# Spreading the group-0 attention output projection over two trips of the TensorE image loop

A Trainium2 kernel in raw Bass, reviewed for correctness before it was run.

## The reference

~~~python
import numpy as np
import jax
import jax.numpy as jnp
def _softmax(x, axis=-1):
    return jax.nn.softmax(x, axis=axis)
def _gelu(x):
    return jax.nn.gelu(x, approximate=True)
def _silu(x):
    return jax.nn.silu(x)
def _sigmoid(x):
    return jax.nn.sigmoid(x)
def _layernorm(x, axis=-1, eps=1e-05):
    m = jnp.mean(x, axis=axis, keepdims=True)
    v = jnp.var(x, axis=axis, keepdims=True)
    return (x - m) / jnp.sqrt(v + eps)
def _scatter_add(tgt, idx, src, axis=0):
    return tgt.at[idx].add(src)
def _segment_sum(src, seg, n):
    return jax.ops.segment_sum(src, seg, n)
kernel_name = 'mk_vit_tower_d1_tok_img768_r4_52b52c'
def setup_inputs(seed: int=0):
    np.random.seed(seed)
    _w = jnp.asarray
    def _rec_inputs():
        import jax
        import jax.numpy as jnp
        _rk = jax.random.key(seed)
        x = -0.00016672 + 0.999947 * jax.random.normal(jax.random.fold_in(_rk, 1), (16, 96, 96, 3), jnp.float32)
        return x
    x = _rec_inputs()
    def _L0_tok_setup():
        import jax, jax.numpy as jnp
        import numpy as np
        PATCH = 16
        def _patchify(images, p):
            B, H, W, C = images.shape
            gh, gw = (H // p, W // p)
            x = images.reshape(B, gh, p, gw, p, C)
            x = x.transpose(0, 1, 3, 2, 4, 5)
            return x.reshape(B, gh * gw, p * p * C)
        key = jax.random.key(seed)
        k1, k2, k3 = jax.random.split(key, 3)
        B, H, C, p, D = (64, 96, 3, PATCH, 192)
        N = (H // p) ** 2
        images = jax.random.normal(k1, (B, H, H, C), dtype=jnp.float32)
        W_proj = jax.random.normal(k2, (p * p * C, D), dtype=jnp.float32) * (1.0 / np.sqrt(p * p * C))
        b_proj = jnp.zeros((D,), dtype=jnp.float32)
        pos_table = jax.random.normal(k3, (N, D), dtype=jnp.float32) * 0.02
        return {'images': images, 'W_proj': W_proj, 'b_proj': b_proj, 'pos_table': pos_table}
    _L0_tok_all = _L0_tok_setup()
    _L0_tok_in = {k: v for k, v in _L0_tok_all.items() if k in ('W_proj', 'b_proj', 'pos_table')}
    del _L0_tok_all
    def _L0_attn_setup():
        import jax, jax.numpy as jnp
        import numpy as np
        H = 12
        def _attn(q, k, v):
            D = q.shape[-1]
            scores = jnp.einsum('bhnd,bhmd->bhnm', q, k) / jnp.sqrt(jnp.asarray(D, q.dtype))
            p = jax.nn.softmax(scores, axis=-1)
            return jnp.einsum('bhnm,bhmd->bhnd', p, v)
        key = jax.random.key(seed)
        ks = jax.random.split(key, 5)
        B, N, C = (2, 512, 192)
        s = 0.02
        return {'x': jax.random.normal(ks[0], (B, N, C), jnp.float32), 'Wq': jax.random.normal(ks[1], (C, 2 * C), jnp.float32) * s, 'Wk': jax.random.normal(ks[2], (C, 2 * C), jnp.float32) * s, 'Wv': jax.random.normal(ks[3], (C, C), jnp.float32) * s, 'lambda_p': jnp.zeros((H, 1, 1), jnp.float32), 'Wo': jax.random.normal(ks[4], (C, C), jnp.float32) * s, 'bo': jnp.zeros((C,), jnp.float32)}
    _L0_attn_all = _L0_attn_setup()
    _L0_attn_in = {k: v for k, v in _L0_attn_all.items() if k in ('Wq', 'Wk', 'Wv', 'lambda_p', 'Wo', 'bo')}
    del _L0_attn_all
    def _L0_ffn_setup():
        import jax, jax.numpy as jnp
        import numpy as np
        B, T, C, H, E, TOPK, DR = (2, 512, 192, 768, 8, 2, 24)
        def _normalize(v, axis=-1, eps=1e-12):
            return v / jnp.maximum(jnp.linalg.norm(v, axis=axis, keepdims=True), eps)
        key = jax.random.key(seed)
        ks = jax.random.split(key, 16)
        std = 0.02
        n = lambda k, shape, s=std: (s * jax.random.normal(k, shape)).astype(jnp.float32)
        emb = jax.random.normal(ks[3], (E, DR), dtype=jnp.float32)
        emb = emb / (jnp.linalg.norm(emb, axis=-1, keepdims=True) + 1e-08)
        return {'x': jax.random.normal(ks[0], (B, T, C), dtype=jnp.float32), 'router_w': n(ks[1], (E, C)), 'probe_w': n(ks[2], (DR, C)), 'router_emb': emb, 'fatigue': jnp.zeros((E,), jnp.float32), 'energy': jnp.ones((E,), jnp.float32), 'w_fast1': n(ks[4], (E, C, H)), 'w_slow1': n(ks[5], (E, C, H)), 'h_fast1': n(ks[6], (E, C, H), 0.005), 'm_gate1': jax.random.uniform(ks[7], (E,), dtype=jnp.float32), 'b1': jnp.zeros((E, H), jnp.float32), 'w_fast2': n(ks[8], (E, H, C)), 'w_slow2': n(ks[9], (E, H, C)), 'h_fast2': n(ks[10], (E, H, C), 0.005), 'm_gate2': jax.random.uniform(ks[11], (E,), dtype=jnp.float32), 'b2': jnp.zeros((E, C), jnp.float32)}
    _L0_ffn_all = _L0_ffn_setup()
    _L0_ffn_in = {k: v for k, v in _L0_ffn_all.items() if k in ('router_w', 'probe_w', 'router_emb', 'fatigue', 'energy', 'w_fast1', 'w_slow1', 'h_fast1', 'm_gate1', 'b1', 'w_fast2', 'w_slow2', 'h_fast2', 'm_gate2', 'b2')}
    del _L0_ffn_all
    return {'x': x, 'L0_tok_W_proj': _L0_tok_in['W_proj'], 'L0_tok_b_proj': _L0_tok_in['b_proj'], 'L0_tok_pos_table': _L0_tok_in['pos_table'], 'L0_attn_Wq': _L0_attn_in['Wq'], 'L0_attn_Wk': _L0_attn_in['Wk'], 'L0_attn_Wv': _L0_attn_in['Wv'], 'L0_attn_lambda_p': _L0_attn_in['lambda_p'], 'L0_attn_Wo': _L0_attn_in['Wo'], 'L0_attn_bo': _L0_attn_in['bo'], 'L0_ffn_router_w': _L0_ffn_in['router_w'], 'L0_ffn_probe_w': _L0_ffn_in['probe_w'], 'L0_ffn_router_emb': _L0_ffn_in['router_emb'], 'L0_ffn_fatigue': _L0_ffn_in['fatigue'], 'L0_ffn_energy': _L0_ffn_in['energy'], 'L0_ffn_w_fast1': _L0_ffn_in['w_fast1'], 'L0_ffn_w_slow1': _L0_ffn_in['w_slow1'], 'L0_ffn_h_fast1': _L0_ffn_in['h_fast1'], 'L0_ffn_m_gate1': _L0_ffn_in['m_gate1'], 'L0_ffn_b1': _L0_ffn_in['b1'], 'L0_ffn_w_fast2': _L0_ffn_in['w_fast2'], 'L0_ffn_w_slow2': _L0_ffn_in['w_slow2'], 'L0_ffn_h_fast2': _L0_ffn_in['h_fast2'], 'L0_ffn_m_gate2': _L0_ffn_in['m_gate2'], 'L0_ffn_b2': _L0_ffn_in['b2']}
def reference(x, L0_tok_W_proj, L0_tok_b_proj, L0_tok_pos_table, L0_attn_Wq, L0_attn_Wk, L0_attn_Wv, L0_attn_lambda_p, L0_attn_Wo, L0_attn_bo, L0_ffn_router_w, L0_ffn_probe_w, L0_ffn_router_emb, L0_ffn_fatigue, L0_ffn_energy, L0_ffn_w_fast1, L0_ffn_w_slow1, L0_ffn_h_fast1, L0_ffn_m_gate1, L0_ffn_b1, L0_ffn_w_fast2, L0_ffn_w_slow2, L0_ffn_h_fast2, L0_ffn_m_gate2, L0_ffn_b2):
    import jax
    import jax.numpy as jnp
    def _L0_tok_ref(images, W_proj, b_proj, pos_table):
        import jax, jax.numpy as jnp
        import numpy as np
        PATCH = 16
        def _patchify(images, p):
            B, H, W, C = images.shape
            gh, gw = (H // p, W // p)
            x = images.reshape(B, gh, p, gw, p, C)
            x = x.transpose(0, 1, 3, 2, 4, 5)
            return x.reshape(B, gh * gw, p * p * C)
        patches = _patchify(images, PATCH)
        emb = jnp.einsum('bnk,kd->bnd', patches, W_proj) + b_proj
        return emb + pos_table[None, :, :]
    def _L0_attn_ref(x, Wq, Wk, Wv, lambda_p, Wo, bo):
        import jax, jax.numpy as jnp
        import numpy as np
        H = 12
        def _attn(q, k, v):
            D = q.shape[-1]
            scores = jnp.einsum('bhnd,bhmd->bhnm', q, k) / jnp.sqrt(jnp.asarray(D, q.dtype))
            p = jax.nn.softmax(scores, axis=-1)
            return jnp.einsum('bhnm,bhmd->bhnd', p, v)
        B, N, C = x.shape
        D = C // H
        q = (x @ Wq).reshape(B, N, 2, H, D).transpose(2, 0, 3, 1, 4)
        k = (x @ Wk).reshape(B, N, 2, H, D).transpose(2, 0, 3, 1, 4)
        v = (x @ Wv).reshape(B, N, H, D).transpose(0, 2, 1, 3)
        out1 = _attn(q[0], k[0], v)
        out2 = _attn(q[1], k[1], v)
        lam = jnp.exp(lambda_p)
        out = out1 - lam * out2
        out = out.transpose(0, 2, 1, 3).reshape(B, N, C)
        return out @ Wo + bo
    def _L0_ffn_ref(x, router_w, probe_w, router_emb, fatigue, energy, w_fast1, w_slow1, h_fast1, m_gate1, b1, w_fast2, w_slow2, h_fast2, m_gate2, b2):
        import jax, jax.numpy as jnp
        import numpy as np
        B, T, C, H, E, TOPK, DR = (2, 512, 192, 768, 8, 2, 24)
        def _normalize(v, axis=-1, eps=1e-12):
            return v / jnp.maximum(jnp.linalg.norm(v, axis=axis, keepdims=True), eps)
        Bd, Td, Cd = x.shape
        logits = jnp.einsum('btc,ec->bte', x, router_w)
        tok_proxy = x.mean(axis=-1, keepdims=True)
        router_gain = jnp.linalg.norm(router_emb, axis=-1)
        base_bias = 0.02 * tok_proxy
        gain_bias = 0.02 * tok_proxy * router_gain
        tok_unit = _normalize(jnp.einsum('btc,dc->btd', x, probe_w))
        align_bias = 0.02 * jnp.einsum('btd,ed->bte', tok_unit, _normalize(router_emb))
        logits = logits + base_bias + gain_bias + align_bias + 0.1 * energy - 0.1 * fatigue
        g, idx = jax.lax.top_k(logits, TOPK)
        gates = jax.nn.softmax(g, axis=-1)
        N = Bd * Td
        gates_full = jnp.zeros((N, E), x.dtype).at[jnp.arange(N)[:, None], idx.reshape(N, TOPK)].set(gates.reshape(N, TOPK))
        flat_x = x.reshape(N, Cd)
        def body(acc, p):
            wf1, ws1, hf1, mg1, bb1, wf2, ws2, hf2, mg2, bb2, ge = p
            W1 = wf1 + mg1 * ws1 + hf1
            h = jnp.square(jnp.maximum(flat_x @ W1 + bb1, 0.0))
            W2 = wf2 + mg2 * ws2 + hf2
            y = h @ W2 + bb2
            return (acc + ge[:, None] * y, None)
        out, _ = jax.lax.scan(body, jnp.zeros((N, Cd), x.dtype), (w_fast1, w_slow1, h_fast1, m_gate1, b1, w_fast2, w_slow2, h_fast2, m_gate2, b2, gates_full.T))
        return out.reshape(Bd, Td, Cd)
    h = _L0_tok_ref(x, L0_tok_W_proj, L0_tok_b_proj, L0_tok_pos_table)
    h = h + _L0_attn_ref(_layernorm(h, axis=-1), L0_attn_Wq, L0_attn_Wk, L0_attn_Wv, L0_attn_lambda_p, L0_attn_Wo, L0_attn_bo)
    h = h + _L0_ffn_ref(_layernorm(h, axis=-1), L0_ffn_router_w, L0_ffn_probe_w, L0_ffn_router_emb, L0_ffn_fatigue, L0_ffn_energy, L0_ffn_w_fast1, L0_ffn_w_slow1, L0_ffn_h_fast1, L0_ffn_m_gate1, L0_ffn_b1, L0_ffn_w_fast2, L0_ffn_w_slow2, L0_ffn_h_fast2, L0_ffn_m_gate2, L0_ffn_b2)
    return h
_drawn_inputs = setup_inputs
def setup_inputs(seed=0):
    import zlib
    import numpy as np
    out = dict(_drawn_inputs(seed))
    spreads = {'L0_tok_b_proj': (0.0, 0.1),
     'L0_attn_lambda_p': (0.0, 0.8),
     'L0_attn_bo': (0.0, 0.517),
     'L0_ffn_fatigue': (0.0, 0.594),
     'L0_ffn_energy': (1.0, 0.555),
     'L0_ffn_b1': (0.0, 0.357),
     'L0_ffn_b2': (0.0, 0.8)}
    factors = {'L0_attn_Wq': 8.0,
     'L0_attn_Wk': 8.0,
     'L0_attn_Wv': 8.0,
     'L0_attn_Wo': 8.0,
     'L0_ffn_probe_w': 39.397,
     'L0_ffn_router_emb': 37.138,
     'L0_ffn_h_fast1': 3.737,
     'L0_ffn_m_gate1': 3.048,
     'L0_ffn_h_fast2': 4.38,
     'L0_ffn_m_gate2': 3.767}
    for name, (base, spread) in spreads.items():
        noise = np.random.default_rng([zlib.crc32(name.encode()), seed]).standard_normal(out[name].shape)
        drawn = base * np.exp(spread * noise) if base else spread * noise
        out[name] = jnp.asarray(drawn.astype(out[name].dtype))
    for name, factor in factors.items():
        out[name] = (out[name] * factor).astype(out[name].dtype)
    return out
~~~

## The kernel before

This version deadlocked:

~~~text
DeadlockException: Deadlock detected!
simulate(): machine quiescent with 45 timeline(s) still parked — deadlock:
  core 0 I-2950: parked on SemWait { wait: SyncWait { sync_type: semaphore, id: 160, ant_name: Some("s_taken"), wait_mode: sem_ge_imm, wait_value: Some(14), wait_reg: None }, receive_overhead_ns: 8 }
  core 0 I-2952: parked on DeviceAcquire { device: Engine { engine: Activation, component: WAIT_STAGE }, role: OTHER, parts: DeviceParts { mask: 65535, mode: 0 } }
  core 0 I-3950: parked on SemWait { wait: SyncWait { sync_type: semaphore, id: 159, ant_name: Some("s_ready"), wait_mode: sem_ge_imm, wait_value: Some(14), wait_reg: None }, receive_overhead_ns: 7 }
  core 0 I-3952: parked on DeviceAcquire { device: Engine { engine: DVE, component: WAIT_STAGE }, role: OTHER, parts: DeviceParts { mask: 65535, mode: 0 } }
  core 0 I-3954: parked on DeviceAcquire { device: Engine { engine: DVE, component: WAIT_STAGE }, role: OTHER, parts: DeviceParts { mask: 65535, mode: 0 } }
  core 0 I-4955: parked on SemWait { wait: SyncWait { sync_type: semaphore, id: 164, ant_name: Some("rec_done"), wait_mode: sem_ge_imm, wait_value: Some(13), wait_reg: None }, receive_overhead_ns: 35 }
  core 0 I-4957: parked on DeviceAcquire { device: Engine { engine: Pool, component: WAIT_STAGE }, role: OTHER, parts: DeviceParts { mask: 65535, mode: 0 } }
  core 0 I-4959: parked on DeviceAcquire { device: Engine { engine: Pool, component: WAIT_STAGE }, role: OTHER, parts: DeviceParts { mask: 65535, mode: 0 } }
[cut]
~~~

Parts that the change does not touch are left out, as marked.

~~~python
from contextlib import ExitStack
import numpy as np
import concourse.bass as bass
from concourse import mybir
F32 = mybir.dt.float32
F32R = mybir.dt.float32r
F16 = mybir.dt.float16
I32 = mybir.dt.int32
U32 = mybir.dt.uint32
ALU = mybir.AluOpType
ACT = mybir.ActivationFunctionType
AX = mybir.AxisListType.X
IMAGES, SIDE, CH, PATCH = 16, 96, 3, 16
GRID = SIDE // PATCH
KEYS = GRID * GRID
TOK = IMAGES * KEYS
C = 192
KP = C // 2
PK = PATCH * PATCH * CH // 128
GROUPS = 2
GI = IMAGES // GROUPS
GT = TOK // GROUPS
TT = 96
NT = TOK // TT
TG = NT // GROUPS
HEADS, D = 12, 16
TRI = 3
ROWS = TRI * KEYS
NTRI = HEADS // TRI
QC = 4
E, HID = 8, 768
HC = HID // 128
CAP = 256
ST = CAP // 128
ROUNDS = -(-TOK // CAP)
XROW = C + 4
DR = 24
EPS = 1e-5
BEYOND = 4096.0
FALLBACK_LINKS = 12
SBANK = (4, 0)
QKBANK = (2, 3, 0, 1)
RANKBANK = (3, 1)
# ... lines 44 to 52 left out
SMALL = _next
def build(nc, patches, pos, wqk, wvo, small, w1, w2, wsmall, out):
    ctx = ExitStack()
    with ctx:
        def sb(name, shape, dt=F32):
            return ctx.enter_context(nc.sbuf_tensor(name, shape, dt))
        def sem(name):
            return ctx.enter_context(nc.semaphore(name))
        psum = ctx.enter_context(nc.psum_tensor("psum", [128, 8, 512], F32))
        bank = [psum[:, i, :] for i in range(8)]
        v_dram = nc.dram_tensor("v_rows", [2, TOK, C], F32, kind="Internal").ap()
        xs_dram = nc.dram_tensor("slot_rows", [E * CAP, XROW], F32, kind="Internal").ap()
        acc_dram = nc.dram_tensor("sum_rows", [TOK + CAP, C], F32, kind="Internal").ap()
# ... lines 66 to 73 left out
        PW = TOK + C
# ... lines 75 to 78 left out
        QKN = 2 * 2 * QC * 128
        VON = 2 * 2 * C
# ... lines 81 to 101 left out
        xT = sb("xT", [KP, 2, 2, GT], F32R)
        qb = sb("qb", [128, 2, QC, GI, 128], F16)
        kT = sb("kT", [128, 2, QC, GT], F16)
        vrow = sb("vrow", [TT, TG, 2, C])
        vb = sb("vb", [128, GROUPS * GI * 2 * 2 * TRI * D])
        vbd = vb[0:2 * KEYS, :].rearrange("p (g b a j n) -> p g b a j n", g=GROUPS, b=GI, a=2, j=TRI)
        ex = sb("ex", [ROWS, 3, 2 * NTRI, KEYS])
        dif = sb("dif", [ROWS, 4, NTRI, KEYS])
# ... lines 110 to 186 left out
            sem("un_clamped"), sem("un_pow"), sem("gap_done"), sem("gexp_done"), sem("row_done"))
        hots_done, rank_ready, rank_taken, count_ready = (
            sem("hots_done"), sem("rank_ready"), sem("rank_taken"), sem("count_ready"))
        count_taken = sem("count_taken")
        idx_done, rounds_done, sidx_done = sem("idx_done"), sem("rounds_done"), sem("sidx_done")
        w_added = [sem("w1_added"), sem("w2_added")]
        w_sum = [sem("w1_sum"), sem("w2_sum")]
        w_hi = [sem("w1_hi"), sem("w2_hi")]
        w_lo = [sem("w1_lo"), sem("w2_lo")]
        xg_ready, xg_hi, xg_lo = sem("xg_ready"), sem("xg_hi"), sem("xg_lo")
        l1_ready, relu_done, sq_done, h_hi, h_lo = (
            sem("l1_ready"), sem("relu_done"), sem("sq_done"), sem("h_hi"), sem("h_lo"))
        y_ready, yT_done, yb_ready, yg_done = sem("y_ready"), sem("yT_done"), sem("yb_ready"), sem("yg_done")
        dve_self = sem("dve_self")
        pool_self = sem("pool_self")
        def at(eng, s, value):
            if not isinstance(value, int) or value > 0:
                eng.wait_ge(s, value)
        ident = small_of("ident")
        identR = ident[0:ROWS, 0:ROWS]
        qmask = small_of("qmask")
        def group(i):
            return i // TG, i % TG
        def bc(ap, axis, n):
            a = ap.unsqueeze(axis)
            shape = list(a.shape)
            shape[axis] = n
            return a.to_broadcast(shape)
        def outputs(u):
            first = 2 * u * KEYS - u // (GI // 2) * GT
            src = bank[7][0:KP, 0:4 * KEYS].rearrange("p (b k n) -> p k b n", b=2, k=2)
            return src, [oT[:, s, :, first:first + 2 * KEYS].rearrange("p k (b n) -> p k b n", b=2)
                         for s in range(2)]
        def gain_w(n, part):
            return wsm[0:(KP if part == 0 else 128), n % E, HC + 2 + part:HC + 3 + part]
        def rounds_of(eng):
            eng.wait_ge(rounds_done, 1)
            return eng.value_load(rounds_i[0:1, 0:1], min_val=1, max_val=ROUNDS)
        def more_rounds(eng, body):
            n = rounds_of(eng)
            with eng.If(n > 1):
                with eng.Fori(1, n) as r:
                    body(r)
            return n
        block = ctx.enter_context(nc.Block())
        @block.sync
        def _(sp):
            for k in range(PK):
                sp.dma_start(pwraw[:, k, :], patches[:, k, :]).then_inc(patch_in[k], 16)
            sp.dma_start(qkraw, wqk).then_inc(qk_in, 16)
            sp.dma_start(voraw, wvo).then_inc(vo_in, 16)
            sp.dma_start(wsm[:, :, :], wsmall).then_inc(wsmall_in, 16)
            def load1(r, e):
                at(sp, w_lo[0], E * r + e - 1)
                if isinstance(r, int) and r == 0 and e == 1:
                    sp.wait_ge(pw_lo, PK)
                sp.dma_start(stage1[0:KP, e % 2], w1[e]).then_inc(st1_in[e % 2], 16)
            def load2(r, e):
                at(sp, w_lo[1], E * r + e - 1)
                if isinstance(r, int) and r == 0 and e == 1:
                    sp.wait_ge(qk_lo0, 1)
                    sp.wait_ge(vo_lo, 1)
                sp.dma_start(stage2[:, e % 2], w2[e]).then_inc(st2_in[e % 2], 16)
            load1(0, 0)
            load2(0, 0)
            load1(0, 1)
            load2(0, 1)
            load1(0, 2)
            load2(0, 2)
            sp.wait_ge(xs_in[3], 16)
            load1(0, 3)
            load2(0, 3)
            load1(0, 4)
            for e in range(4, E):
                if e + 1 < E:
                    load1(0, e + 1)
                load2(0, e)
            def fallback(r):
                for e in range(E):
                    load1(r, e)
                    load2(r, e)
            n = more_rounds(sp, fallback)
            sp.wait_ge(added, n * (E * ST * 16))
            sp.dma_start(out, acc_dram[0:TOK, :]).then_inc(out_done, 16)
            sp.wait_ge(out_done, 16)
        @block.tensor
        def _(pe):
            mm = nc.tensor.matmul
            def three(out_, a, b, start, stop):
                mm(out_, a[0], b[0], start=start, stop=False)
                mm(out_, a[0], b[1], start=False, stop=False)
                return mm(out_, a[1], b[0], start=False, stop=stop)
            pe.wait_ge(small_in, 16)
            pe.wait_ge(memset_done, 1)
            pe.wait_ge(emb_sq, 1)
            for k in range(2):
                mm(bank[6][0:KP, k * E:(k + 1) * E], small_of("probe", DR)[:, k * KP:(k + 1) * KP],
                   small_of("embT", DR), start=True, stop=True)
            mm(bank[6][0:KP, 2 * E:3 * E], ones[0:DR, 0:KP], embsq[:, :], start=True, stop=True) \
                .then_inc(gain_ps, 1)
            for k in range(PK):
                pe.wait_ge(pw_lo, k + 1)
                for i in range(NT):
                    last = three(bank[i][0:TT, 0:C],
                                 [a[:, k, i * TT:(i + 1) * TT] for a in (pwh, pwl)],
                                 [a[:, k, TOK:] for a in (pwh, pwl)], k == 0, k == PK - 1)
                    if k == PK - 1:
                        last.then_inc(emb_ready, 1)
            def xT_tile(i):
                g, t = group(i)
                pe.wait_ge(xn_done, i + 1)
                at(pe, xT_lo, i - 1)
                if i == 0:
                    pe.wait_ge(rmat_done, 1)
                for k in range(2):
                    last = nc.tensor.transpose(bank[6 + i % 2][0:KP, k * TT:(k + 1) * TT],
                                               xnr[:, t, k * KP:(k + 1) * KP], ident[0:TT, 0:TT])
                last.then_inc(xT_ready, 1)
            def qk(g, chunks):
                pe.wait_ge(xT_lo, TG * (g + 1))
                pe.wait_ge(qk_lo0, 1)
                for m in chunks:
                    n = 2 * QC * g + m
                    if m >= 4:
                        pe.wait_ge(qk_lo, n - 3)
                    elif g and m < 2:
                        pe.wait_ge(v_taken, NT)
                    elif g:
                        pe.wait_ge(s_taken, GI)
                    else:
                        pe.wait_ge(emb_taken, QKBANK[m] + 1)
                    for k in range(2):
                        last = three(bank[QKBANK[n % 4]][:, 0:GT], [w[:, k, m % 2, m // 2, :] for w in wq],
                                     [xT[:, s, k, :] for s in range(2)], k == 0, k == 1)
                    last.then_inc(qk_ready, 1)
            def v(g):
                pe.wait_ge(vo_lo, 1)
                pe.wait_ge(xT_lo, TG * (g + 1))
                for t in range(TG):
                    i = TG * g + t
                    if i < 2:
                        pe.wait_ge(qk_lo, 2 * QC - 3 + i)
                    else:
                        pe.wait_ge(v_taken, i - 1)
                    for k in range(2):
                        last = three(bank[2 + i % 2][0:TT, 0:C],
                                     [xT[:, s, k, t * TT:(t + 1) * TT] for s in range(2)],
                                     [w[:, k, 0, :] for w in wv], k == 0, k == 1)
                    last.then_inc(v_ready, 1)
            def scores(b):
                g, bi = b // GI, b % GI
                at(pe, s_taken, b - 1)
                if b < 2:
                    pe.wait_ge(emb_taken, NT)
                if bi == 0:
                    pe.wait_ge(qk_lo, 2 * QC * (g + 1))
                for c in range(QC):
                    for t in range(2):
                        rows = slice(64 * t, 64 * t + 64)
                        o = psum[:, SBANK[b % 2] + t, c * KEYS:(c + 1) * KEYS]
                        last = three(o, [qb[rows, s, c, bi, :] for s in range(2)],
                                     [kT[rows, s, c, bi * KEYS:(bi + 1) * KEYS] for s in range(2)],
                                     True, True)
                last.then_inc(s_ready, 1)
            def dT_pair(u):
                pe.wait_ge(dif_done, 2 * u + 2)
                at(pe, dT_taken, u)
                if u == 0:
                    pe.wait_ge(xT_lo, NT)
                for m in range(4):
                    b = 2 * u + m // 2
                    last = nc.tensor.transpose(
                        bank[6][0:2 * KEYS, m * ROWS:(m + 1) * ROWS],
                        dif[:, b % 4, 2 * (m % 2):2 * (m % 2) + 2, :].rearrange("p j n -> p (j n)"),
                        identR)
                last.then_inc(dT_ready, 1)
            def pv_pair(u):
                g = u // (GI // 2)
                pe.wait_ge(dT_taken, u + 1)
                pe.wait_ge(v_in[g], 32)
                at(pe, oT_done, u)
                if u == 0:
                    pe.wait_ge(xT_lo, NT)
                for m in range(4):
                    bi = (2 * u + m // 2) % GI
                    for j in range(TRI):
                        last = mm(bank[7][2 * D * j:2 * D * (j + 1), m * KEYS:(m + 1) * KEYS],
                                  vbd[:, g, bi, m % 2, j, :],
                                  dT[:, u % 2, m, j * KEYS:(j + 1) * KEYS], start=True, stop=True)
                last.then_inc(pv_ready, 1)
            def wo(g):
                pe.wait_ge(oT_done, GI // 2 * (g + 1))
                pe.wait_ge(v_taken, NT)
                for t in range(TG):
                    i = TG * g + t
                    at(pe, h2_done, i - 1)
                    at(pe, rt_taken, g)
                    at(pe, rank_taken, g)
                    for k in range(2):
                        last = three(bank[2 + i % 2][0:TT, 0:C],
                                     [oT[:, s, k, t * TT:(t + 1) * TT] for s in range(2)],
                                     [w[:, k, 1, :] for w in wv], k == 0, k == 1)
                    last.then_inc(wo_ready, 1)
            def router(g):
                pe.wait_ge(h2_done, TG * (g + 1))
                at(pe, rank_taken, g)
                for t in range(TG + 1):
                    if t < TG:
                        i = TG * g + t
                        pe.wait_ge(x2_done, i + 1)
                        at(pe, x2T_taken, i)
                        for k in range(2):
                            last = nc.tensor.transpose(bank[3][0:KP, k * TT:(k + 1) * TT],
                                                       xrow[:, i, k * KP:(k + 1) * KP],
                                                       ident[0:TT, 0:TT])
                        last.then_inc(x2T_ready, 1)
                    if t > 0:
                        i = TG * g + t - 1
                        pe.wait_ge(x2T_taken, i + 1)
                        for k in range(2):
                            last = mm(bank[2][0:TT, (t - 1) * (2 * E + DR):t * (2 * E + DR)],
                                      x2T[:, i % 2, k, :], rmat[:, k, :], start=(k == 0), stop=(k == 1))
                        last.then_inc(rt_ready, 1)
            def ranks(g):
                pe.wait_ge(consts16, 2)
                pe.wait_ge(hots_done, g + 1)
                if g:
                    pe.wait_ge(s_taken, IMAGES)
                else:
                    pe.wait_ge(x2T_taken, TG)
                rb = bank[RANKBANK[g]]
                o = rb[0:TT, g * TG * E:(g + 1) * TG * E]
                mm(o, before16[:, :], hots[:, TG * g:TG * (g + 1), :].rearrange("p t e -> p (t e)"),
                   start=True, stop=False, skip_group_check=True)
                for j in range(TG * (g + 1) - 1):
                    first = max(j + 1, TG * g)
                    last = mm(rb[0:TT, first * E:(g + 1) * TG * E], ones16[:, 0:TT],
                              bc(hots[:, j, :], 1, TG * (g + 1) - first), start=False,
                              stop=(j == TG * (g + 1) - 2), skip_group_check=True)
                last.then_inc(rank_ready, 1)
            def counts():
                pe.wait_ge(oT_done, IMAGES // 2)
                for i in range(NT):
                    last = mm(bank[7][:, 0:E], ones16[:, :], hots[:, i, :], start=(i == 0), stop=(i == NT - 1))
                last.then_inc(count_ready, 1)
            for i in range(TG):
                xT_tile(i)
            qk(0, range(2 * QC))
            v(0)
            for b in range(IMAGES):
                if b == GI - 1:
                    qk(1, range(0, 2))
                scores(b)
                if b < TG:
                    xT_tile(TG + b)
                if b == TG:
                    v(1)
                if b >= 5 and b % 2:
                    pv_pair((b - 5) // 2)
                if b >= 4 and b % 2 == 0:
                    dT_pair((b - 4) // 2)
                if b == GI - 1:
                    qk(1, range(2, 2 * QC))
                if b == GI + 4:
                    wo(0)
            dT_pair(IMAGES // 2 - 2)
            router(0)
            pv_pair(IMAGES // 2 - 2)
            dT_pair(IMAGES // 2 - 1)
            ranks(0)
            pv_pair(IMAGES // 2 - 1)
            wo(1)
            router(1)
            ranks(1)
            counts()
            def slot_rows(r, e):
                pe.wait_ge(xs_in[e // 2], (r + 1) * 16)
                at(pe, xg_lo, E * r + e)
                if e == 0:
                    pe.wait_ge(s_taken, IMAGES)
                for k in range(2):
                    for s in range(ST):
                        last = nc.tensor.transpose(
                            bank[0][0:KP, k * CAP + s * 128:k * CAP + (s + 1) * 128],
                            xs[:, e * ST + s, k * KP:(k + 1) * KP], ident[:, :])
                last.then_inc(xg_ready, 1)
            def layer1(r, e, p):
                n = E * r + e
                if p == 0:
                    pe.wait_ge(xg_lo, n + 1)
                    pe.wait_ge(w_lo[0], n + 1)
                at(pe, relu_done, 3 * (n - 1) + p + 1)
                if isinstance(r, int) and n == 0:
                    pe.wait_ge(*((rank_taken, GROUPS), (rt_taken, GROUPS), (x2T_taken, NT))[p])
                for q in range(2):
                    for k in range(2):
                        last = three(bank[1 + p][:, q * CAP:(q + 1) * CAP],
                                     [w[e % 2][:, k, (2 * p + q) * 128:(2 * p + q + 1) * 128]
                                      for w in (w1h, w1l)],
                                     [xg[e % 2][:, s, k, :] for s in range(2)], k == 0, k == 1)
                last.then_inc(l1_ready, 1)
            def layer2(r, e, p):
                n = E * r + e
                pe.wait_ge(h_lo, 3 * n + p + 1)
                if p == 0:
                    pe.wait_ge(w_lo[1], n + 1)
                    at(pe, yT_done, n)
                    if isinstance(r, int) and n == 0:
                        pe.wait_ge(s_taken, IMAGES)
                for q in range(2):
                    for m in range(2):
                        c = 2 * p + q
                        last = three(bank[4 + m][0:KP, 0:CAP],
                                     [w[e % 2][:, c, m * KP:(m + 1) * KP] for w in (w2h, w2l)],
                                     [a[e % 2][:, c, :] for a in (hh, hl)], c == 0, c == HC - 1)
                if p == 2:
                    last.then_inc(y_ready, 1)
            def back(r, e):
                n = E * r + e
                pe.wait_ge(yT_done, n + 1)
                at(pe, yg_done, n)
                if isinstance(r, int) and n == 0:
                    pe.wait_ge(dT_taken, IMAGES // 2)
                for s in range(ST):
                    for m in range(2):
                        last = nc.tensor.transpose(
                            bank[6][:, s * C + m * KP:s * C + (m + 1) * KP],
                            yT[:, m, s * 128:(s + 1) * 128], ident[0:KP, 0:KP])
                last.then_inc(yb_ready, 1)
            slot_rows(0, 0)
            for s in range(E + 1):
                if s < E:
                    layer1(0, s, 0)
                if s >= 2:
                    back(0, s - 2)
                if s >= 1:
                    layer2(0, s - 1, 0)
                if s + 1 < E:
                    slot_rows(0, s + 1)
                for p in (1, 2):
                    if s < E:
                        layer1(0, s, p)
                    if s >= 1:
                        layer2(0, s - 1, p)
            back(0, E - 1)
            def fallback(r):
                for e in range(E):
                    slot_rows(r, e)
                    for p in range(3):
                        layer1(r, e, p)
                    for p in range(3):
                        layer2(r, e, p)
                    back(r, e)
            more_rounds(pe, fallback)
        @block.scalar
        def _(act):
            act.dma_start(sm[:, :], small).then_inc(small_in, 16)
            act.dma_start(h[:, :, :], pos).then_inc(pos_in, 16)
            for k in range(PK):
                act.wait_ge(patch_in[k], 16)
                nc.scalar.activation(pwh[:, k, :], pwraw[:, k, :], ACT.Copy).then_inc(pw_hi, 1)
            act.wait_ge(qk_in, 16)
            nc.scalar.activation(fr[0:KP, 0, 0:QKN], qkraw, ACT.Copy).then_inc(qk_hi0, 1)
            act.wait_ge(vo_in, 16)
            nc.scalar.activation(fr[0:KP, 0, QKN:QKN + VON], voraw, ACT.Copy).then_inc(vo_hi, 1)
            act.wait_ge(small_in, 16)
            nc.scalar.activation(lam[:, :], small_of("lam", ROWS), ACT.Exp).then_inc(lam_done, 1)
            def xT_high(i):
                g, t = group(i)
                act.wait_ge(xT_ready, i + 1)
                if i == TG:
                    act.wait_ge(v_ready, TG)
                nc.scalar.activation(xT[:, 0, :, t * TT:(t + 1) * TT],
                                     bank[6 + i % 2][0:KP, 0:2 * TT].rearrange("p (k n) -> p k n", k=2),
                                     ACT.Copy).then_inc(xT_hi, 1)
            def qk_high(g):
                if g:
                    act.wait_ge(s_ready, GI * g)
                else:
                    act.wait_ge(q_zeroed, 1)
                for m in range(2 * QC):
                    n, c = 2 * QC * g + m, m // 2
                    act.wait_ge(qk_ready, n + 1)
                    src = bank[QKBANK[n % 4]][:, 0:GT]
                    if m % 2:
                        nc.scalar.activation(kT[:, 0, c, :], src, ACT.Copy).then_inc(qk_hi, 1)
                    else:
                        src = src.rearrange("p (b n) -> p b n", b=GI)
                        for j in range(TRI):
                            last = nc.scalar.activation(
                                qb[:, 0, c, :, j * KEYS:(j + 1) * KEYS], src, ACT.Copy,
                                scale=qmask[:, j:j + 1])
                        last.then_inc(qk_hi, 1)
            def v_rows(g):
                for t in range(TG):
                    i = TG * g + t
                    act.wait_ge(v_ready, i + 1)
                    if g:
                        act.wait_ge(v_out[0], 32)
                    if i == 0:
                        act.wait_ge(v_zeroed, 1)
                    for s in range(2):
                        last = nc.scalar.activation(
                            vrow[:, t, s, :].rearrange("p (m t n) -> p m t n", t=2, n=D)[:, :, s, :],
                            bank[2 + i % 2][0:TT, s * KP:(s + 1) * KP].rearrange("p (m n) -> p m n", n=D),
                            ACT.Copy)
                    last.then_inc(v_taken, 1)
                act.wait_ge(v_taken, TG * (g + 1))
                for s in range(2):
                    act.dma_start(v_dram[s, g * GT:(g + 1) * GT, :].rearrange("(t p) c -> p t c", p=TT),
                                  vrow[:, :, s, :]).then_inc(v_out[g], 16)
            def v_blocks(g):
                act.wait_ge(v_out[g], 32)
                for s in range(2):
                    act.dma_start(vbd[s * KEYS:(s + 1) * KEYS, g].rearrange("p b a j n -> p b (a j n)"),
                                  v_dram[s, g * GT:(g + 1) * GT, :].rearrange("(b p) n -> p b n", p=KEYS)) \
                       .then_inc(v_in[g], 16)
            def exps(b):
                act.wait_ge(s_taken, b + 1)
                nc.scalar.activation(ex[:, b % 3], ex[:, b % 3], ACT.Exp).then_inc(exp_done, 1)
            def dT_copy(u):
                act.wait_ge(dT_ready, u + 1)
                at(act, pv_ready, u - 1)
                nc.scalar.activation(dT[:, u % 2],
                                     bank[6][0:2 * KEYS, 0:4 * ROWS].rearrange("p (m n) -> p m n", m=4),
                                     ACT.Copy).then_inc(dT_taken, 1)
            def output_high(u):
                act.wait_ge(pv_ready, u + 1)
                if u == GI // 2:
                    act.wait_ge(wo_ready, TG)
                src, halves = outputs(u)
                nc.scalar.activation(halves[0], src, ACT.Copy).then_inc(oT_hi, 1)
            def x2T_copy(i):
                act.wait_ge(x2T_ready, i + 1)
                at(act, rt_ready, i - 1)
                nc.scalar.activation(x2T[:, i % 2],
                                     bank[3][0:KP, 0:2 * TT].rearrange("p (k n) -> p k n", k=2),
                                     ACT.Copy).then_inc(x2T_taken, 1)
            def gap_exp(g):
                act.wait_ge(gap_done, g + 1)
                nc.scalar.activation(gt[:, 1, :], gt[:, 0, :], ACT.Exp).then_inc(gexp_done, 1)
            def w_high(r, e, part):
                n = E * r + e
                act.wait_ge(w_sum[part], n + 1)
                if isinstance(r, int) and n < 2:
                    act.wait_ge(emb_ready, NT)
                if part == 0:
                    at(act, l1_ready, 3 * (n - 1))
                    src = stage1[0:KP, e % 2, 0, :]
                    dst = w1h[e % 2].rearrange("p k n -> p (k n)")
                else:
                    at(act, y_ready, n - 1)
                    src = stage2[:, e % 2, 0, :]
                    dst = w2h[e % 2].rearrange("p k n -> p (k n)")
                nc.scalar.activation(dst, src, ACT.Copy).then_inc(w_hi[part], 1)
            for i in range(TG):
                xT_high(i)
            qk_high(0)
            v_rows(0)
            for b in range(IMAGES):
                if b < TG:
                    xT_high(TG + b)
# ... lines 649 to 657 left out
                if b >= 5 and b % 2:
                    output_high((b - 5) // 2)
                if b == GI - 1:
                    qk_high(1)
            dT_copy(IMAGES // 2 - 2)
# ... lines 663 to 748 left out
        def _(dve):
# ... lines 750 to 824 left out
            def qk_low(g):
                for m in range(2 * QC):
# ... lines 827 to 832 left out
                    else:
                        src = src.rearrange("p (b n) -> p b n", b=GI)
                        for j in range(TRI):
                            cols = slice(j * KEYS, (j + 1) * KEYS)
# ... lines 837 to 840 left out
            def softmax_top(b):
# ... lines 842 to 844 left out
                vec.reduce_max(mx[:, b % 2, :].rearrange("p (c t) -> p c t", t=2), s, AX).then_inc(mx_done, 1)
                if b >= 1 and b != GI:
                    softmax_sum(b - 1)
                dve.wait_ge(mx_done, b + 1)
                at(dve, dif_done, b - 2)
                vec.tensor_tensor(ex[:, b % 3].rearrange("p (c t) n -> p c t n", t=2), s,
                                  bc(mx[:, b % 2, :].rearrange("p (c t) -> p c t", t=2), 3, KEYS),
                                  ALU.subtract) \
                    .then_inc(s_taken, 1)
                if b >= 1 and b != GI:
                    softmax_scale(b - 1)
            def softmax_sum(b):
# ... lines 857 to 890 left out
            def route_choose(g):
# ... lines 892 to 903 left out
                dve.wait_ge(dve_self, links[0])
                tiles = slice(TG * g, TG * (g + 1))
                link(vec.tensor_copy(topf[:, tiles, :], topi[:, :, 0:2]))
                link(vec.tensor_tensor(
                    hot[:, :, :], bc(small_of("iota", TT), 1, 2 * TG),
                    bc(topf[:, tiles, :].rearrange("p t k -> p (t k)"), 2, E), ALU.is_equal))
                two = hot[:, :, :].rearrange("p (t k) e -> p t k e", k=2)
                vec.tensor_tensor(hots[:, tiles, :], two[:, :, 0, :], two[:, :, 1, :], ALU.add) \
                    .then_inc(hots_done, 1)
                link(vec.tensor_scalar(base[:, tiles, :], topf[:, tiles, :], float(CAP), None, ALU.mult))
                dve.wait_ge(gexp_done, g + 1)
                link(vec.tensor_scalar(gt[:, 2, :], gt[:, 1, :], 1.0, None, ALU.add))
                link(vec.reciprocal(gt[:, 3, :], gt[:, 2, :]))
                link(vec.tensor_tensor(xrow[:, tiles, C + 1], gt[:, 1, :], gt[:, 3, :], ALU.mult))
                vec.tensor_copy(xrow[:, tiles, C + 3], topf[:, tiles, 0])
                vec.tensor_tensor(xrow[:, tiles, C + 2], gt[:, 3, :], xrow[:, tiles, C + 1], ALU.subtract) \
                    .then_inc(row_done, 1)
            def route_rank(g):
                tiles = slice(TG * g, TG * (g + 1))
                dve.wait_ge(rank_ready, g + 1)
                src = bank[RANKBANK[g]][0:TT, g * TG * E:(g + 1) * TG * E].rearrange("p (t e) -> p t e", t=TG)
                vec.tensor_tensor(rk[:, :, :, :], hot[:, :, :].rearrange("p (t k) e -> p t k e", k=2),
                                  bc(src, 2, 2), ALU.mult).then_inc(rank_taken, 1)
                dve.wait_ge(rank_taken, g + 1)
                link(vec.reduce_sum(rank[:, tiles, :], rk[:, :, :, :], AX))
                place_rows(tiles, 0)
            def place_rows(tiles, r):
                a, b = rank[:, tiles, :], base[:, tiles, :]
                link(vec.tensor_scalar(live[:, 0, tiles, :], a, 0.0, None, ALU.is_ge), r)
                link(vec.scalar_tensor_tensor(live[:, 1, tiles, :], a, float(CAP), live[:, 0, tiles, :],
                                              ALU.is_lt, ALU.mult), r)
                link(vec.scalar_tensor_tensor(place[:, tiles, :], a, -BEYOND, b, ALU.add, ALU.add), r)
                link(vec.tensor_tensor(place[:, tiles, :], place[:, tiles, :], live[:, 1, tiles, :],
                                       ALU.mult), r)
                vec.tensor_scalar(idx[:, tiles, :], place[:, tiles, :], BEYOND, None, ALU.add) \
                    .then_inc(idx_done, 1)
            def count_rounds():
# ... lines 941 to 1013 left out
            for b in range(IMAGES):
# ... lines 1015 to 1017 left out
                if b >= 6 and b % 2 == 0:
                    output_low((b - 6) // 2)
                if b == GI - 1:
                    softmax_sum(b)
                    softmax_scale(b)
                    qk_low(1)
                if b == GI + 5:
                    residual(0)
                if b == GI + 6:
                    ln2(0)
            softmax_sum(IMAGES - 1)
# ... lines 1029 to 1090 left out
        def _(pool):
# ... lines 1092 to 1111 left out
            def inverse_std(ln, g):
                tiles = slice(TG * g, TG * (g + 1))
                pool.wait_ge(mv_done, (ln * GROUPS + g + 1) * TG)
                link(gp.tensor_scalar(rstd[:, ln, tiles], mv[:, ln, tiles, 1], EPS, 1.0, ALU.add, ALU.mult))
                gp.tensor_tensor(rstd[:, ln, tiles], rstd[:, ln, tiles], nhalf[0:TT, 0:TG], ALU.pow) \
                    .then_inc(rstd_done, 1)
            def difference(b):
# ... lines 1119 to 1169 left out
            for b in range(IMAGES):
                difference(b)
                if b == GI + 4:
                    inverse_std(1, 0)
            probe_norm(0)
# ... lines 1175 to 1203 left out
_INPUTS = ("patches", "pos", "wqk", "wvo", "small", "w1", "w2", "wsmall")
def kernel(**inputs):
# ... lines 1206 to 1214 left out
    arrays["pos"] = chunks(np.tile(a["L0_tok_pos_table"], (IMAGES, 1)), NT)
# ... lines 1216 to 1220 left out
    arrays["wqk"] = wqk.reshape(KP, -1)
    wo = chunks(a["L0_attn_Wo"], 2).reshape(2, TRI, D, 2, C).swapaxes(0, 1).reshape(KP, 2, C)
    wvc = a["L0_attn_Wv"].reshape(C, 2, 2, TRI * D).swapaxes(1, 2).reshape(C, C)
    arrays["wvo"] = np.stack([chunks(wvc, 2), wo], 2).reshape(KP, -1)
    arrays["w1"] = np.stack([a[f + n].reshape(E, 2, KP, HID).swapaxes(1, 2).reshape(E, KP, W1N)
                             for n in ("w_slow1", "w_fast1", "h_fast1")], 2)
# ... lines 1227 to 1244 left out
    put("energy", np.tile(a[f + "energy"], (128, 1)))
    put("fatigue", np.tile(a[f + "fatigue"], (128, 1)))
    put("iota", np.tile(np.arange(E, dtype=np.float32), (128, 1)))
# ... lines 1248 to 1250 left out
    put("expert", np.tile((n // ST).astype(np.float32), (128, 1)))
    put("bo", np.tile(a["L0_attn_bo"], (128, 1)))
    put("bp", np.tile(a["L0_tok_b_proj"], (128, 1)))
# ... lines 1254 to 1260 left out
    ins = [nc.dram_tensor(k, v.shape, mybir.dt.from_np(v.dtype), kind="ExternalInput").ap()
           for k, v in arrays.items()]
    out = nc.dram_tensor("out_rows", (TOK, C), F32, kind="ExternalOutput").ap()
# ... lines 1264 to 1267 left out
~~~

## The change

The kernel runs the first image group's output projection, residual and second layer norm inside the second group's softmax loop, so that TensorE, VectorE, ScalarE and Pool stay busy together. The projection has three token tiles but only two PSUM banks, so its third tile can start only once VectorE has taken the first into the residual. `wo` now takes a tile range: tiles 0 and 1 are issued at trip `GI + 4`, and tile 2 at `GI + 5` after that trip's `scores`. The second group still calls it over all tiles after the loop.

~~~diff
--- before.py
+++ after.py
@@ -373,12 +373,12 @@
                         last = mm(bank[7][2 * D * j:2 * D * (j + 1), m * KEYS:(m + 1) * KEYS],
                                   vbd[:, g, bi, m % 2, j, :],
                                   dT[:, u % 2, m, j * KEYS:(j + 1) * KEYS], start=True, stop=True)
                 last.then_inc(pv_ready, 1)
-            def wo(g):
+            def wo(g, tiles):
                 pe.wait_ge(oT_done, GI // 2 * (g + 1))
                 pe.wait_ge(v_taken, NT)
-                for t in range(TG):
+                for t in tiles:
                     i = TG * g + t
                     at(pe, h2_done, i - 1)
                     at(pe, rt_taken, g)
                     at(pe, rank_taken, g)
@@ -447,16 +447,18 @@
                     dT_pair((b - 4) // 2)
                 if b == GI - 1:
                     qk(1, range(2, 2 * QC))
                 if b == GI + 4:
-                    wo(0)
+                    wo(0, range(0, 2))
+                if b == GI + 5:
+                    wo(0, range(2, TG))
             dT_pair(IMAGES // 2 - 2)
             router(0)
             pv_pair(IMAGES // 2 - 2)
             dT_pair(IMAGES // 2 - 1)
             ranks(0)
             pv_pair(IMAGES // 2 - 1)
-            wo(1)
+            wo(1, range(TG))
             router(1)
             ranks(1)
             counts()
             def slot_rows(r, e):
~~~

## The check

The check is the build for the chip, then a run in the instruction-level simulator with its race detector on. The run must end, and the outputs must be finite and agree with the reference within bounds. The ways it can end:

A. it passes
B. a data race: two accesses to the same memory (SBUF, PSUM or DRAM) that nothing orders, a PSUM bank conflict among them
C. a semaphore race: a wait that different increments can meet, or an increment or clear that is not ordered with a wait and can change what the wait sees
D. deadlock or hang: instructions wait on each other for ever, whether the build finds the cycle, the simulator stops, or the run times out
E. NaN or inf turns up in an output or on the way
F. wrong values: finite, but they differ from the reference by more than the check allows
G. a read of memory that was never written or still holds another tile's data, or an access out of bounds
H. the build refuses the kernel: no space, an operand or instruction that the hardware rules do not allow, or a check of the builder such as low-precision accumulation
I. the chip stops the program with an error

## The review, before the run

The constants are TOK = 576, NT = 6, TG = 3, GI = 8 and IMAGES = 16. Only TensorE's order changes.

**The old cycle.** At b = 12 the old `wo(0)` reached i = 2 and waited `at(pe, h2_done, i - 1)`, that is h2_done ≥ 1. VectorE produces this in `residual(0)` at b = 13, after `softmax_top(13)`. That call needs s_ready ≥ 14 from `scores(13)`, which stood behind `wo(0)`. The dump agrees: VectorE waits for s_ready 14, ScalarE for s_taken 14 and Pool for rec_done 13.

**The new order on TensorE.**
- At b = 12 it runs `scores(12)`, `dT_pair(4)`, then tiles 0 and 1. The h2_done thresholds are −1 and 0, so `at` emits no wait. oT_done ≥ 4 comes from `output_low(3)` at VectorE's b = 12, which the dump shows as passed.
- At b = 13 it runs `scores(13)` (s_taken ≥ 12), then `pv_pair(4)` (dT_taken ≥ 5, oT_done ≥ 4), then tile 2 (h2_done ≥ 1).

**VectorE at b = 13.** `softmax_top(13)` needs s_ready 14, dif_done ≥ 11 and image 12's exponentials, none of which lies behind tile 2. `residual(0)` can then take tile 0, release tile 2 and finish.

**ScalarE at b = 13.** `output_high(4)` waits pv_ready ≥ 5 and `act.wait_ge(wo_ready, TG)`. Tile 2 needs only VectorE's tile 0, which follows `softmax_top(13)`. VectorE waits there for exp_done up to image 12, so ScalarE stalling here closes no loop. `dT_copy(4)` must precede `output_high(4)`. Its call is hidden, but the nine missing lines and the later `dT_copy(IMAGES // 2 - 2)` fit an even-trip schedule.

**Pool.** `inverse_std(1, 0)` follows `difference(12)` and waits mv_done ≥ 9, two first-norm groups plus group 0 of the second. VectorE must reach those statistics without `difference(13)`. `softmax_top(14)` asks dif_done ≥ 12 and `softmax_top(15)` asks 13, which `difference(12)` has already supplied.

**Trips 14 and 15.** `dT_pair(5)` needs dif_done 12. `output_low(4)` needs `output_high(4)`, released by tile 2. `pv_pair(5)` needs oT_done 5. All lie upstream.

**PSUM.** The Trainium skill's PSUM page says two engines may not touch one bank and quadrant at once.
- `wo` uses banks 2, 3, 2. Tile 2 re-enters bank 2 only after h2_done ≥ 1.
- Their earlier users are closed by v_taken ≥ 6 and by `scores(8)` waiting qk_lo ≥ 16.
- Scores use banks 4/5 and 0/1, dT uses bank 6 and pv uses bank 7, so the trips between the two halves do not touch banks 2 and 3.
- `router(0)` waits h2_done ≥ 3. `wo(1)` waits rt_taken ≥ 1 and rank_taken ≥ 1 before entering banks 2 and 3.

**oT reuse.** Group 1 overwrites the same columns from u = 4. The high half waits wo_ready ≥ 3. The low half is written at b = 14, after `residual(0)`, and should also be ordered by oT_hi. The split keeps `pv_pair(4)` off oT, since it writes only bank 7.

**Counts.** wo_ready still rises by 3 per group, `range(0, 2)` and `range(2, TG)` cover tiles 0 to 2 once each, and `wo(1, range(TG))` is unchanged. The repeated oT_done and v_taken waits are already satisfied.

**Numerics and layout.** Operands, shapes and accumulation flags are the same. Each tile's six matmuls remain one group in one bank.

**Least trust.** The handoff after the loop deserves it: `dT_pair(6)`, `router(0)`, `pv_pair(6)`, `dT_pair(7)`, `ranks(0)`, `pv_pair(7)`. ScalarE must place `x2T_copy(0..2)` before `output_high(6)`. VectorE and ScalarE must agree on `route_choose(0)`, `gap_exp(0)` and `output_low(6)`. Those lines are hidden, and the preceding run stopped before them. The visible waits show no contradiction.

Chances: A 0.66, B 0.08, C 0.03, D 0.13, E 0.01, F 0.05, G 0.02, H 0.01, I 0.01.

Forecast: A

## The result

The version passed the check.

## Why

**What the earlier run shows.** The version before the change deadlocked, and this one passed the same check. The diff touches only where `wo`'s tiles stand in TensorE's order, so that placement decides the outcome.

The old code order, with GI = 8, was as follows.
- On TensorE, `wo(0)` stood at trip 12, after `scores(12)` and before `scores(13)`. Its third tile waits at `at(pe, h2_done, i - 1)`, which is h2_done ≥ 1.
- On VectorE, `residual(0)` stands at trip 13, after `softmax_top(13)`. That needs s_ready ≥ 14, which the last matmul of `scores(13)` supplies.

The waiter stood ahead of the matmuls that its holder needed. The dump agrees: VectorE is parked on s_ready 14, ScalarE on s_taken 14 and Pool on rec_done 13. TensorE's own wait is not in the printed part of the dump; it follows from the code.

**Why the new order ends.** Tiles 0 and 1 have h2_done thresholds of −1 and 0, so `at` emits no wait. Trip 12 therefore ends and `scores(13)` can issue. Tile 2 stands at `if b == GI + 5:`, after that trip's `scores(b)`. VectorE can finish `softmax_top(13)`, take tile 0 in `residual(0)` and release tile 2.

Keeping all three tiles together at trip 12, or placing tile 2 at trip 13 but ahead of `scores(13)`, would restore the old order of tile 2 and `scores(13)`. The second form was not run.

**ScalarE.** `output_high(4)` at trip 13 waits for pv_ready ≥ 5 and for `act.wait_ge(wo_ready, TG)`. On TensorE `pv_pair(4)` and tile 2 both stand in trip 13 after `scores(13)`, and neither waits for a ScalarE step behind `output_high(4)`. In the old run ScalarE was parked on s_taken 14, not on pv_ready. So the exponentials of image 13 stand ahead of `output_high(4)`, as the position of the omitted lines suggests. `dT_copy(4)` must stand ahead of it too, since `pv_pair(4)` needs dT_taken ≥ 5. Its call is omitted, but the completed run requires that order.

**Pool.** `inverse_std(1, 0)` holds Pool after `difference(12)`, which leaves dif_done at 13. `softmax_top(14)` and `softmax_top(15)` ask for 12 and 13, so VectorE can reach `ln2(0)` at trip 14 without `difference(13)`.

**PSUM banks.** The three tiles use banks 2, 3 and 2. The h2_done ≥ 1 wait orders VectorE's read of tile 0 before tile 2 overwrites bank 2. Work issued between the halves uses banks 0 and 1 (scores of image 13) and 7 (`pv_pair(4)`). Earlier users of banks 2 and 3 are closed by `pe.wait_ge(v_taken, NT)` and by `scores(8)` waiting qk_lo ≥ 16. Dropping the h2_done wait would end the deadlock by letting tile 2 overwrite unread data; not run.

**oT.** The output of u = 4 lands in columns 0 to 71, which only tile 0 (0 to 95) reads. Tile 0 precedes `pv_pair(4)` on TensorE, and the wo_ready wait covers all three tiles besides.

**Counts.** `range(0, 2)` and `range(2, TG)` cover each tile once, so wo_ready still rises by 3 per group. An overlapping second range would raise it early and rewrite bank 3 without a wait; not run.

**Not settled.** The omitted bodies of `residual`, `ln2` and the steps after the loop are known only through the pass. The runs show nothing about speed.

## On a chip

No run on a chip is shown. The Trainium skill's PSUM page says the hardware does not arbitrate two engines on one bank and quadrant but raises an error, so on a chip banks 2 and 3 rest on the waits in the code, those on h2_done, v_taken, qk_lo, rt_taken and rank_taken among them; a simulator pass does not measure chip timing or arithmetic.

## The review in hindsight

The review was right, and the deciding step was this: "At b = 12 it runs `scores(12)`, `dT_pair(4)`, then tiles 0 and 1. The h2_done thresholds are −1 and 0, so `at` emits no wait." It first rebuilt the old cycle from the code and checked it against the dump's three semaphore values. Then it checked that the only tile of `wo(0)` with a real h2_done wait now stands behind `scores(13)`.

It also looked for a second cycle through ScalarE's `wo_ready` wait and Pool's `inverse_std(1, 0)`, two other places where an engine stops until the projection or what follows it is done.

Two points could have been tighter. For oT it said that group 1 overwrites the same columns from u = 4, placed the low half after `residual(0)`, and added that it "should also be ordered by oT_hi". Working out `first` gives columns 0 to 71 for u = 4, which only tile 0 reads. For `dT_copy(4)` it relied on the shape of the omitted lines, which was fair. It could have drawn more from ScalarE's parked value in the dump, which fixes the exponentials of image 13 ahead of `output_high(4)`.

## What to carry to other kernels

When an in-order engine issues more tiles than it has banks for, find the first tile whose wait depends on another engine freeing a bank. List what that other engine must receive before it gets there; none of it may stand behind the waiting tile. Moving only that tile past the matmuls the consumer needs was enough here, with every wait and bank kept. After such a move, recheck the waits that count the whole group, since other engines now stop until the later tile.
